# A change to a kernel

A Trainium2 kernel in Tile for eight cores. Each change is traced through the code before it is run; then its result is given, and at the end why.

## The inputs

From the reference program:

~~~python
kernel_name = 'mk_perceiver_d1_seqx_r8_101271'
~~~

The reference program's inputs, by name, type and shape, before any split over the cores:

~~~text
x: bfloat16 [2, 128, 256]
ctx_2048: bfloat16 [2, 2048, 256]
L0_xattn_Wq: bfloat16 [256, 256]
L0_xattn_Wk: bfloat16 [256, 256]
L0_xattn_Wv: bfloat16 [256, 256]
L0_attn_W_qkv: bfloat16 [256, 768]
L0_attn_b_qkv: bfloat16 [768]
L0_attn_W_out: bfloat16 [256, 256]
L0_attn_b_out: bfloat16 [256]
L0_ffn_gate_w: bfloat16 [64, 256]
L0_ffn_w_gate_up: bfloat16 [64, 352, 256]
L0_ffn_w_down: bfloat16 [64, 256, 176]
L0_ffn_ws_gate_up: bfloat16 [704, 256]
L0_ffn_ws_down: bfloat16 [256, 352]
~~~

## The kernel

This version passes the check below.

~~~python
import math
import concourse.bass as bass
from concourse import mybir
from concourse.bass import MemoryType
from concourse.masks import make_identity
from contextlib import ExitStack
BF = mybir.dt.bfloat16
F32 = mybir.dt.float32
ACT = mybir.ActivationFunctionType
ALU = mybir.AluOpType
AX = mybir.AxisListType
ET = mybir.EngineType
HG = ("core_b", "hbm")
ALL8 = ("core_a", "core_b", "hbm")
def input_shard_spec():
    return {
        "x": ("core_a", None, None),
        "ctx_2048": ("core_a", None, None),
        "L0_xattn_Wk": (HG, None),
        "L0_xattn_Wv": (HG, None),
        "L0_attn_W_qkv": (None, HG),
        "L0_attn_b_qkv": (HG,),
        "L0_ffn_w_gate_up": (ALL8, None, None),
        "L0_ffn_w_down": (ALL8, None, None),
        "L0_ffn_ws_down": (None, ALL8),
    }
def bc(ap, axis, n):
    ap = ap.unsqueeze(axis)
    shape = list(ap.shape)
    shape[axis] = n
    return ap.to_broadcast(shape)
def kernel(tc, ins, outs):
    with ExitStack() as es:
        _kernel(tc, ins, outs, es)
def _kernel(tc, ins, outs, es):
    nc = tc.nc
    full = lambda h: h[tuple(slice(None) for _ in h.shape)]
    ins = {n: full(h) for n, h in ins.items()}
    out = full(outs[0])
    x_d, ctx_d = ins["x"], ins["ctx_2048"]
    groups = [list(range(8))]
    cst = es.enter_context(tc.tile_pool(name="cst", bufs=1))
    wrk = es.enter_context(tc.tile_pool(name="wrk", bufs=2))
    region = tc.manual_schedule(engines={ET.PE, ET.Activation, ET.DVE, ET.SP, ET.Pool})
    region.__enter__()
    xs = cst.tile([128, 256], BF, name="xs")
    wkv = cst.tile([128, 256], BF, name="wkv")
    wq = cst.tile([128, 2, 256], BF, name="wq")
    ctx = cst.tile([128, 16, 256], BF, name="ctx")
    starts, chunks = [0, 2, 4, 8, 12], [2, 2, 4, 4, 4]
    def load_ctx(c):
        s, n = starts[c], chunks[c]
        nc.sync.dma_start(
            out=ctx[:, s : s + n, :],
            in_=ctx_d[0, s * 128 : (s + n) * 128, :].rearrange("(p n) d -> p n d", n=n),
        )
    nc.scalar.dma_start(out=wq[:], in_=ins["L0_xattn_Wq"].rearrange("(o p) d -> p o d", p=128))
    nc.scalar.preload_act_table_set("natural_log_exp_and_others")
    nc.sync.dma_start(out=xs[:], in_=x_d[0])
    nc.sync.dma_start(out=wkv[0:64, :], in_=ins["L0_xattn_Wk"])
    nc.sync.dma_start(out=wkv[64:128, :], in_=ins["L0_xattn_Wv"])
    for c in range(5):
        load_ctx(c)
    ps = es.enter_context(tc.tile_pool(name="ps", bufs=1, space=MemoryType.PSUM))
    cnt = [0, 0, 0]
    def bk(b, shape, dt=F32):
        cnt[0] += 1
        return ps.tile(shape, dt, name=f"b{b}_{cnt[0]}", offset=2048 * b, bufs=1)
    def ps_s():
        cnt[1] += 1
        return bk(2 * ((cnt[1] + 1) % 2), [128, 2, 512])
    def ps_tr(shape, dt=BF):
        cnt[2] += 1
        return bk(4 + cnt[2] % 2, shape, dt)
    def ps_pj(shape):
        return bk(6, shape)
    ones = cst.tile([128, 128], BF, name="ones")
    nc.vector.memset(ones[:], 1.0)
    eps5 = cst.tile([128, 1], F32, name="eps5")
    nc.vector.memset(eps5[:], 1e-5)
    eps6 = cst.tile([128, 1], F32, name="eps6")
    nc.vector.memset(eps6[:], 1e-6)
    pid = nc.vector.partition_id()
    grp = pid % 4
    bat = pid // 4
    idf = cst.tile([128, 128], F32, name="idf")
    make_identity(nc, idf[:])
    idb = cst.tile([128, 128], BF, name="idb")
    nc.vector.tensor_copy(idb[:], idf[:])
    acc = bk(7, [128, 2, 128])
    def warm(n):
        for _ in range(n):
            nc.tensor.matmul(
                acc[:, 0, :], lhsT=ones[:], rhs=ones[:], start=True, stop=True, skip_group_check=True
            )
    warm(22)
    wgu_d = ins["L0_ffn_w_gate_up"]
    gu = cst.tile([128, 2, 11, 256], BF, name="gu")
    wd = cst.tile([128, 2, 8, 176], BF, name="wd")
    wqkv = cst.tile([128, 2, 192], BF, name="wqkv")
    wout = cst.tile([64, 4, 256], BF, name="wout")
    bout = cst.tile([128, 256], BF, name="bout")
    brow = cst.tile([1, 192], BF, name="brow")
    gw = cst.tile([64, 256], BF, name="gw")
    sgu = cst.tile([44, 2, 256], BF, name="sgu")
    sd = cst.tile([128, 2, 44], BF, name="sd")
    nc.sync.dma_start(out=wqkv[:], in_=ins["L0_attn_W_qkv"].rearrange("(k p) n -> p k n", p=128))
    nc.sync.dma_start(out=brow[:], in_=ins["L0_attn_b_qkv"].unsqueeze(0))
    for s in range(2):
        nc.sync.dma_start(
            out=gu[:, s], in_=wgu_d[:, s * 176 : (s + 1) * 176, :].rearrange("e (j i) d -> e j i d", i=11)
        )
    nc.sync.dma_start(out=wout[:], in_=ins["L0_attn_W_out"].rearrange("(g p) n -> p g n", p=64))
    nc.sync.dma_start(out=bout[:], in_=ins["L0_attn_b_out"].partition_broadcast(128))
    nc.sync.dma_start(out=gw[:], in_=ins["L0_ffn_gate_w"])
    for hh in range(2):
        nc.sync.dma_start(
            out=wd[:, hh], in_=ins["L0_ffn_w_down"][:, hh * 128 : (hh + 1) * 128, :].rearrange("e p f -> p e f")
        )
    wsg = ins["L0_ffn_ws_gate_up"].rearrange("(s f) d -> f s d", s=2)
    nc.sync.dma_start(out=sgu[:], in_=wsg[bass.ds(nc.sync.partition_id() * 44, 44), :, :])
    nc.sync.dma_start(out=sd[:], in_=ins["L0_ffn_ws_down"].rearrange("(k p) f -> p k f", p=128))
    vaug = cst.tile([128, 16, 8, 32], BF, name="vaug")
    for v in range(4):
        nc.gpsimd.memset(vaug[:, 4 * v : 4 * v + 4], 0.0)
        nc.gpsimd.memset(vaug[:, 4 * v : 4 * v + 4, :, 8:9], 1.0)
    vs = cst.tile([128, 4, 17], BF, name="vs")
    mpad = cst.tile([128, 4, 32], BF, name="mpad")
    wqk = cst.tile([128, 2, 2, 4, 32], BF, name="wqk")
    bpad = cst.tile([1, 2, 4, 32], BF, name="bpad")
    qmask = cst.tile([128, 4], F32, name="qmask")
    nc.vector.tensor_reduce(
        qmask[:], idf[:].rearrange("p (c h d) -> p h c d", c=4, h=4), axis=AX.XY, op=ALU.add
    )
    st1 = wrk.tile([128, 6], F32, name="st1")
    mv1 = wrk.tile([128, 2], F32, name="mv1")
    nc.vector.bn_stats(st1[:], xs[:])
    nc.vector.bn_aggr(mv1[:], st1[:])
    xc = wrk.tile([128, 256], BF, name="xc")
    nc.vector.tensor_scalar(xc[:], xs[:], mv1[:, 0:1], None, op0=ALU.subtract)
    epsq = wrk.tile([128, 1], F32, name="epsq")
    nc.vector.tensor_scalar(epsq[:], mv1[:, 1:2], 1e-5, 1e-6, op0=ALU.add, op1=ALU.mult)
    def cp(eng, o, i):
        nc.vector.tensor_copy(o, i) if eng == "v" else nc.scalar.copy(o, i)
    kT = cst.tile([128, 8, 128], BF, name="kT")
    U = [dict() for _ in range(5)]
    def stepA(u, eng="v"):
        s, n = starts[u], chunks[u]
        ptr = ps_tr([128, n, 2, 128])
        for t in range(n):
            for k in range(2):
                nc.tensor.transpose(ptr[:, t, k, :], ctx[:, s + t, k * 128 : (k + 1) * 128], idb[:])
        cT = wrk.tile([128, 4, 2, 128], BF, name="cT")
        nc.vector.tensor_copy(cT[:, 0:n], ptr[:])
        U[u]["cT"] = cT
    def stepB(u, pk):
        n, cT = chunks[u], U[u]["cT"]
        for t in range(n):
            for k in range(2):
                nc.tensor.matmul(pk[:, t, :], lhsT=cT[:, t, k, :], rhs=wkvT[:, k, :], start=(k == 0), stop=(k == 1))
        U[u]["pk"] = pk
    def kview(t, n, s):
        return t.rearrange("p n (h d s) -> p (n h) d s", h=8, s=2)[:, :, :, s]
    def stepB2(u):
        n = chunks[u]
        kv = wrk.tile([128, 4, 128], BF, name="kv")
        nc.vector.tensor_copy(kv[:, 0:n], U[u]["pk"][:, 0:n])
        U[u]["kv"] = kv
    def stepC(u):
        s, n = starts[u], chunks[u]
        kv = U[u]["kv"][:, 0:n]
        ksq = wrk.tile([128, 32, 8], F32, name="ksq")
        nc.gpsimd.tensor_tensor(ksq[:, 0 : 8 * n], kview(kv, n, 0), kview(kv, n, 0), op=ALU.mult)
        nc.gpsimd.tensor_copy(vaug[:, s : s + n, :, 0:8].rearrange("p n h d -> p (n h) d"), kview(kv, n, 1))
        U[u]["ksq"] = ksq
    def stepD(u):
        n = chunks[u]
        ssk = wrk.tile([128, 32], F32, name="ssk", bufs=5)
        nc.vector.tensor_reduce(ssk[:, 0 : 8 * n], U[u]["ksq"][:, 0 : 8 * n], axis=AX.X, op=ALU.add)
        U[u]["ssk"] = ssk
    def stepE(u):
        m = 8 * chunks[u]
        lnk = wrk.tile([128, 32], F32, name="lnk")
        nc.scalar.activation(lnk[:, 0:m], U[u]["ssk"][:, 0:m], ACT.Ln, bias=eps6[:], scale=0.125)
        rk = wrk.tile([128, 32], F32, name="rk", bufs=5)
        nc.scalar.activation(rk[:, 0:m], lnk[:, 0:m], ACT.Exp, scale=-0.5)
        U[u]["rk"] = rk
    def stepF(u, src):
        m = 8 * chunks[u]
        kh = wrk.tile([128, 32, 8], BF, name="kh", bufs=5)
        nc.vector.tensor_tensor(kh[:, 0:m], src, bc(U[u]["rk"][:, 0:m], 2, 8), op=ALU.mult)
        U[u]["kh"] = kh
    def stepG(u):
        s, n = starts[u], chunks[u]
        pkt = ps_tr([128, n // 2, 128])
        khf = U[u]["kh"][:].rearrange("p a d -> p (a d)")
        for t in range(n // 2):
            nc.tensor.transpose(pkt[:, t, :], khf[:, t * 128 : (t + 1) * 128], idb[:])
        nc.vector.tensor_copy(kT[:, s // 2 : (s + n) // 2, :], pkt[:])
    def lnk(u):
        m = 8 * chunks[u]
        U[u]["lnk"] = wrk.tile([128, 32], F32, name="lnk")
        nc.scalar.activation(U[u]["lnk"][:, 0:m], U[u]["ssk"][:, 0:m], ACT.Ln, bias=eps6[:], scale=0.125)
    def rk(u):
        m = 8 * chunks[u]
        U[u]["rk"] = wrk.tile([128, 32], F32, name="rk", bufs=5)
        nc.scalar.activation(U[u]["rk"][:, 0:m], U[u]["lnk"][:, 0:m], ACT.Exp, scale=-0.5)
    wqT = cst.tile([128, 2, 2, 32], BF, name="wqT")
    pwq = [bk(0, [128, 2, 128], BF), bk(3, [128, 2, 128], BF)]
    for k in range(2):
        for o in range(2):
            nc.tensor.transpose(pwq[k][:, o, :], wq[:, o, k * 128 : (k + 1) * 128], idb[:])
    pxc = bk(1, [128, 2, 128], BF)
    for k in range(2):
        nc.tensor.transpose(pxc[:, k, :], xc[:, k * 128 : (k + 1) * 128], idb[:])
    p = bk(4, [128, 2, 128], BF)
    for k in range(2):
        nc.tensor.transpose(p[:, k, :], wkv[:, k * 128 : (k + 1) * 128], idb[:])
    for k in range(2):
        nc.vector.tensor_copy(wqT[:, k], pwq[k][:, :, bass.ds(grp * 32, 32)])
    xcT = cst.tile([128, 2, 128], BF, name="xcT")
    nc.vector.tensor_copy(xcT[:], pxc[:])
    wkvT = cst.tile([128, 2, 128], BF, name="wkvT")
    nc.scalar.copy(wkvT[:], p[:])
    warm(3)
    pq = bk(1, [128, 64])
    for k in range(2):
        nc.tensor.matmul(
            pq[:], lhsT=xcT[:, k, :], rhs=wqT[:, k].rearrange("p o c -> p (o c)"), start=(k == 0), stop=(k == 1)
        )
    sq = wrk.tile([128, 64], F32, name="sq")
    nc.scalar.activation(sq[:], pq[:], ACT.Square)
    ssq = wrk.tile([128, 8], F32, name="ssq")
    nc.vector.tensor_reduce(ssq[:], sq[:].rearrange("p (h d) -> p h d", d=8), axis=AX.X, op=ALU.add)
    stepA(0)
    lnq = wrk.tile([128, 8], F32, name="lnq")
    nc.scalar.activation(lnq[:], ssq[:], ACT.Ln, bias=epsq[:], scale=0.125)
    rq = wrk.tile([128, 8], F32, name="rq")
    nc.scalar.activation(rq[:], lnq[:], ACT.Exp, scale=-0.5)
    stepA(1)
    warm(3)
    pk0 = bk(2, [128, 2, 128])
    stepB(0, pk0)
    qh = wrk.tile([128, 2, 8, 8], BF, name="qh")
    for c in range(2):
        nc.vector.tensor_tensor(qh[:, c], pq[:].rearrange("p (h d) -> p h d", d=8), bc(rq[:], 2, 8), op=ALU.mult)
    pk1 = bk(6, [128, 2, 128])
    for u, pk in ((0, pk0), (1, pk1)):
        if u:
            stepB(1, pk1)
        ksq_ = wrk.tile([128, 32, 8], F32, name="ksq")
        nc.scalar.activation(ksq_[:, 0:16], kview(pk[:], 2, 0), ACT.Square)
        U[u]["ksq"] = ksq_
        stepD(u)
    pqT = [bk(0, [128, 128], BF), bk(3, [128, 128], BF)]
    for c in range(2):
        nc.tensor.transpose(pqT[c][:], qh[:].rearrange("p c h d -> p (c h d)"), idb[:])
    lnk(0)
    rk(0)
    lnk(1)
    qbd = cst.tile([128, 4, 128], BF, name="qbd")
    qbdf = qbd[:].rearrange("p h q -> p (h q)")
    def mask(h):
        if h % 2 == 0:
            nc.vector.tensor_scalar(qbd[:, h, :], pqT[0][:], qmask[:, h : h + 1], None, op0=ALU.mult)
        else:
            nc.scalar.mul(qbd[:, h, :], pqT[1][:], qmask[:, h : h + 1])
    mask(0)
    mask(1)
    rk(1)
    mask(2)
    mask(3)
    stepF(0, kview(pk0[:], 2, 0))
    nc.scalar.copy(vaug[:, 0:2, :, 0:8].rearrange("p n h d -> p (n h) d"), kview(pk0[:], 2, 1))
    ptr2 = ps_tr([128, 4, 2, 128])
    for i in range(4):
        for k in range(2):
            nc.tensor.transpose(ptr2[:, i, k, :], ctx[:, 4 + i, k * 128 : (k + 1) * 128], idb[:])
    warm(8)
    U[2]["cT"] = wrk.tile([128, 4, 2, 128], BF, name="cT")
    nc.vector.tensor_copy(U[2]["cT"][:, 0:2], ptr2[:, 0:2])
    stepF(1, kview(pk1[:], 2, 0))
    nc.scalar.copy(vaug[:, 2:4, :, 0:8].rearrange("p n h d -> p (n h) d"), kview(pk1[:], 2, 1))
    pkt0 = bk(1, [128, 128], BF)
    nc.tensor.transpose(pkt0[:], U[0]["kh"][:].rearrange("p a d -> p (a d)")[:, 0:128], idb[:])
    nc.vector.tensor_copy(kT[:, 0, :], pkt0[:])
    nc.vector.tensor_copy(U[2]["cT"][:, 2:4], ptr2[:, 2:4])
    sps, pts = {}, {}
    def S(t):
        sp = ps_s()
        for j in range(2):
            r = 64 * (t % 2) + 32 * j
            nc.tensor.matmul(
                sp[:, j, :], lhsT=kT[r : r + 32, t // 2, :], rhs=qbdf[r : r + 32, :], start=True, stop=True,
                tile_position=(r, 0),
            )
        sps[t] = sp
    def E(t):
        pt = wrk.tile([128, 2, 4, 128], BF, name="p", bufs=4)
        nc.scalar.activation(pt[:].rearrange("p j h q -> p j (h q)"), sps[t][:], ACT.Exp, scale=float(8 ** -0.5))
        pts[t] = pt
    def PV(t):
        for j in range(2):
            for h in range(4):
                nc.tensor.matmul(
                    acc[32 * h : 32 * h + 32, j, :], lhsT=vaug[:, t, 4 * j + h, :], rhs=pts[t][:, j, h, :],
                    start=(t == 0 and j == 0), stop=(t == 15), tile_position=(0, 32 * h), skip_group_check=True,
                )
    guT = cst.tile([128, 2, 2, 11, 128], BF, name="guT")
    wdT = cst.tile([128, 12, 256], BF, name="wdT")
    sguT = cst.tile([128, 2, 2, 128], BF, name="sguT")
    nc.gpsimd.memset(sguT[:], 0.0)
    nc.gpsimd.memset(wdT[:, 11, :], 0.0)
    gwT = cst.tile([128, 2, 64], BF, name="gwT")
    wdf = wd[:].rearrange("p h e f -> p h (e f)")
    def trG(s, i0, n, eng):
        p = ps_tr([128, 2, 4, 128])
        for k in range(2):
            for i in range(n):
                nc.tensor.transpose(p[:, k, i, :], gu[:, s, i0 + i, k * 128 : (k + 1) * 128], idb[:])
        cp(eng, guT[:, s, :, i0 : i0 + n, :], p[:, :, 0:n, :])
    held = []
    def trD(i0, n, eng):
        p = ps_tr([128, n, 2, 128])
        for i in range(n):
            for k in range(2):
                nc.tensor.transpose(p[:, i, k, :], wdf[:, k, i0 + i :: 11], idb[:])
        held.append((wdT[:, i0 : i0 + n, :].rearrange("p i (k h) -> p i k h", k=2), p))
        if eng:
            trD_evac(eng)
    def trD_evac(eng):
        o, p = held.pop()
        cp(eng, o, p[:])
    def trS(p):
        psg = p[:, 0:176].rearrange("p (s k f) -> p s k f", s=2, k=2)
        for s in range(2):
            for k in range(2):
                nc.tensor.transpose(psg[:, s, k, :], sgu[:, s, k * 128 : (k + 1) * 128], idb[0:44, 0:44])
        psd = p[0:44, 256:512].rearrange("p (k h) -> p k h", k=2)
        for k in range(2):
            nc.tensor.transpose(psd[:, k, :], sd[:, k, :], idb[:])
        pgw = p[:, 512:640].rearrange("p (k e) -> p k e", k=2)
        for k in range(2):
            nc.tensor.transpose(pgw[:, k, :], gw[:, k * 128 : (k + 1) * 128], idb[0:64, 0:64])
        nc.scalar.copy(sguT[:, :, :, 0:44], psg)
        nc.scalar.copy(wdT[0:44, 11, :].rearrange("p (k h) -> p k h", k=2), psd)
        nc.scalar.copy(gwT[:], pgw)
    def prep(u, step):
        if step == "A":
            stepA(u)
        elif step == "B":
            pk = ps_pj([128, chunks[u], 128])
            stepB(u, pk)
        elif step == "B2":
            stepB2(u)
            stepC(u)
        elif step == "D":
            stepD(u)
        elif step == "E":
            stepE(u)
        elif step == "F":
            stepF(u, kview(U[u]["kv"][:, 0 : chunks[u]], chunks[u], 0))
        elif step == "G":
            stepG(u)
    x1 = cst.tile([128, 8, 64], BF, name="x1")
    def stepAh(u, h, part="pv"):
        s = starts[u] + 2 * h
        if "p" in part:
            ptr = U[u][f"ptr{h}"] = ps_tr([128, 2, 2, 128])
            for t in range(2):
                for k in range(2):
                    nc.tensor.transpose(ptr[:, t, k, :], ctx[:, s + t, k * 128 : (k + 1) * 128], idb[:])
        if "v" in part:
            if h == 0:
                U[u]["cT"] = wrk.tile([128, 4, 2, 128], BF, name="cT")
            nc.vector.tensor_copy(U[u]["cT"][:, 2 * h : 2 * h + 2], U[u][f"ptr{h}"][:])
    def stepBh(u, h):
        if h == 0:
            U[u]["pk"] = bk(6, [128, 4, 128])
        pk, cT = U[u]["pk"], U[u]["cT"]
        for t in (2 * h, 2 * h + 1):
            for k in range(2):
                nc.tensor.matmul(pk[:, t, :], lhsT=cT[:, t, k, :], rhs=wkvT[:, k, :], start=(k == 0), stop=(k == 1))
    def stepV(u, eng):
        s, n = starts[u], chunks[u]
        eng.tensor_copy(
            vaug[:, s : s + n, :, 0:8].rearrange("p n h d -> p (n h) d"), kview(U[u]["kv"][:, 0:n], n, 1)
        )
    def stepC2(u):
        n = chunks[u]
        ksq = wrk.tile([128, 32, 8], F32, name="ksq")
        k_ = kview(U[u]["kv"][:, 0:n], n, 0)
        nc.vector.tensor_tensor(ksq[:, 0 : 8 * n], k_, k_, op=ALU.mult)
        U[u]["ksq"] = ksq
        stepV(u, nc.gpsimd)
    gq = []
    for s_ in range(2):
        for i in range(11):
            gq.append((s_, i))
    def trW(n, eng="v"):
        blks = [gq.pop(0) for _ in range(n)]
        p = ps_tr([128, n, 2, 128])
        for a, (s, i) in enumerate(blks):
            for k in range(2):
                nc.tensor.transpose(p[:, a, k, :], gu[:, s, i, k * 128 : (k + 1) * 128], idb[:])
        if all(b[0] == blks[0][0] for b in blks):
            s, i = blks[0]
            cp(eng, guT[:, s, :, i : i + n, :].rearrange("p k i c -> p i k c"), p[:])
        else:
            for a, (s, i) in enumerate(blks):
                cp(eng, guT[:, s, :, i, :], p[:, a])
    stepG(1)
    S(0)
    U[2]["pk"] = bk(6, [128, 4, 128])
    stepB(2, U[2]["pk"])
    S(1)
    warm(4)
    region.__exit__(None, None, None)
    es.enter_context(tc.manual_schedule(engines={ET.PE, ET.Activation, ET.DVE, ET.SP}))
    def sq2():
        ksq = wrk.tile([128, 32, 8], F32, name="ksq")
        U[2]["kk"] = kk = wrk.tile([128, 32, 8], BF, name="kk")
        nc.vector.tensor_copy(kk[:], kview(U[2]["pk"][:], 4, 0))
        nc.vector.tensor_tensor(ksq[:], kk[:], kk[:], op=ALU.mult)
        U[2]["ksq"] = ksq
        stepD(2)
        nc.vector.tensor_copy(
            vaug[:, 4:8, :, 0:8].rearrange("p n h d -> p (n h) d"), kview(U[2]["pk"][:], 4, 1)
        )
    def slotF(u):
        stepF(u, kview(U[u]["kv"][:], 4, 0))
    def kvsq(u):
        stepB2(u)
        stepC2(u)
        stepD(u)
    pre = {
        2: lambda: stepG(2),
        6: lambda: stepG(3),
        10: lambda: stepG(4),
    }
    post = {
        0: lambda: (sq2(), stepAh(3, 0)),
        1: lambda: (stepE(2), stepF(2, U[2]["kk"][:]), stepAh(3, 1), trW(2)),
        2: lambda: stepBh(3, 0),
        3: lambda: (stepBh(3, 1), kvsq(3), trW(2)),
        5: lambda: (stepAh(4, 0), stepAh(4, 1), stepE(3), slotF(3)),
        7: lambda: (stepBh(4, 0), stepBh(4, 1), kvsq(4)),
        9: lambda: (stepE(4), slotF(4), trW(2), trW(2)),
        11: lambda: (trW(2), trW(2)),
        13: lambda: (trW(2), trW(2), consts()),
        14: lambda: trW(2),
    }
    dr = es.enter_context(tc.tile_pool(name="dr", bufs=1, space=MemoryType.DRAM))
    def norm_check():
        z = wrk.tile([128, 136], F32, name="z")
        c = 0
        for s_, r_, m in [(U[u]["ssk"], U[u]["rk"], 8 * chunks[u]) for u in range(5)] + [(ssq, rq, 8)]:
            nc.gpsimd.tensor_tensor(z[:, c : c + m], s_[:, 0:m], r_[:, 0:m], op=ALU.mult)
            nc.gpsimd.tensor_tensor(z[:, c : c + m], z[:, c : c + m], r_[:, 0:m], op=ALU.mult)
            c += m
        nc.gpsimd.tensor_scalar(z[:], z[:], 16.0, None, op0=ALU.is_gt)
        nc.gpsimd.tensor_tensor(z[:, 0:8], z[:, 0:8], z[:, 128:136], op=ALU.add)
        for m in (64, 32, 16, 8, 4, 2, 1):
            nc.gpsimd.tensor_tensor(z[:, 0:m], z[:, 0:m], z[:, m : 2 * m], op=ALU.add)
        zm = wrk.tile([1, 1], F32, name="zm")
        nc.gpsimd.tensor_reduce(zm[:], z[:, 0:1], axis=AX.C, op=ALU.add)
        bad = wrk.tile([1, 1], mybir.dt.int32, name="bad")
        nc.gpsimd.tensor_scalar(bad[:], zm[:, 0:1], 0.0, None, op0=ALU.is_gt)
        return nc.values_load(bad[:], engines=[ET.Pool], min_val=0, max_val=1)
    xown = cst.tile([128, 2, 32], BF, name="xown")
    selx = cst.tile([128, 16], BF, name="selx")
    def consts():
        nc.vector.tensor_copy(selx[:], idb[:, bass.ds(pid * 16, 16)])
        nc.vector.tensor_copy(xown[:], xs[:].rearrange("p (j c) -> p j c", j=2)[:, :, bass.ds(grp * 32, 32)])
        with nc.allow_low_precision(reason="0/1 mask"):
            nc.vector.tensor_reduce(selr[:], idf[:].rearrange("p (r a) -> p a r", r=8), axis=AX.X, op=ALU.add)
    selr = cst.tile([128, 16], BF, name="selr")
    for t in range(16):
        E(t)
        if t in pre:
            pre[t]()
        if t + 2 < 16:
            S(t + 2)
        if t == 15:
            trW(2)
            PV(15)
        elif t % 2 == 0:
            if t:
                PV(t - 1)
            PV(t)
        if t in post:
            post[t]()
        if t == 10:
            cc1_ctx = tc.collective(replica_groups=groups, shared_outs=[x1[:]], sems=1)
            cc1 = cc1_ctx.__enter__()
            unsafe = norm_check()
            nc.gpsimd.memset(vs[:], 1.0)
            nc.gpsimd.memset(mpad[:], 0.0)
            nc.gpsimd.memset(bpad[:], 0.0)
            w4 = wqkv[:].rearrange("p k (h c) -> p k h c", c=48)
            for s in range(2):
                for k in range(2):
                    nc.gpsimd.tensor_copy(wqk[:, s, k], w4[:, k, :, 16 * s : 16 * s + 32])
            for s in range(2):
                nc.gpsimd.tensor_copy(
                    bpad[:, s, :, 0:16], brow[:].rearrange("p (h c) -> p h c", c=48)[:, :, 16 * s : 16 * s + 16]
                )
    def max_attention():
        g = nc.gpsimd
        qd = dr.tile([64, 128], BF, name="qd")
        md = dr.tile([8, 16, 128], F32, name="md")
        me = dr.tile([8, 128], F32, name="me")
        nd = dr.tile([8, 9, 128], F32, name="nd")
        for o in range(2):
            for h in range(4):
                r = 32 * o + 8 * h
                g.dma_start(out=qd[r : r + 8, :], in_=qbd[r : r + 8, h, :])
        qB = cst.tile([128, 64, 128], BF, name="qB")
        g.dma_start(out=qB[:].rearrange("p c q -> p (c q)"), in_=qd[:].flatten().partition_broadcast(128))
        kall = cst.tile([128, 16, 8, 8], BF, name="kall")
        for u in range(5):
            s, n = starts[u], chunks[u]
            g.tensor_copy(kall[:, s : s + n], U[u]["kh"][:, 0 : 8 * n].rearrange("p (t h) d -> p t h d", h=8))
        base = cst.tile([128, 1], F32, name="base")
        g.memset(base[:], math.exp(8 ** -0.5))
        pr = cst.tile([128, 5, 16, 128], F32, name="pr")
        m16 = cst.tile([16, 16, 128], F32, name="m16")
        m1 = cst.tile([1, 128], F32, name="m1")
        mb = cst.tile([128, 128], F32, name="mb")
        n1 = cst.tile([1, 9, 128], F32, name="n1")
        sc = pr[:, 4]
        for h in range(8):
            for e in range(2):
                g.tensor_tensor(
                    pr[:, 0:4], bc(kall[:, :, h, 4 * e : 4 * e + 4].rearrange("p t d -> p d t"), 3, 128),
                    bc(qB[:, 8 * h + 4 * e : 8 * h + 4 * e + 4, :], 2, 16), op=ALU.mult,
                )
                g.tensor_tensor(pr[:, 0:2], pr[:, 0:2], pr[:, 2:4], op=ALU.add)
                if e:
                    g.tensor_tensor(sc, sc, pr[:, 0], op=ALU.add)
                    g.tensor_tensor(sc, sc, pr[:, 1], op=ALU.add)
                else:
                    g.tensor_tensor(sc, pr[:, 0], pr[:, 1], op=ALU.add)
            g.tensor_reduce(m16[0:1], sc, axis=AX.C, op=ALU.max)
            g.dma_start(out=md[h : h + 1], in_=m16[0:1])
            g.dma_start(out=m16[:, 0, :], in_=md[h])
            g.tensor_reduce(m1[:], m16[:, 0, :], axis=AX.C, op=ALU.max)
            g.dma_start(out=me[h : h + 1, :], in_=m1[:])
            g.dma_start(out=mb[:], in_=me[h, :].partition_broadcast(128))
            g.tensor_tensor(sc, sc, bc(mb[:], 1, 16), op=ALU.subtract)
            scf = sc.rearrange("p t q -> p (t q)")
            g.tensor_tensor(scf, base[:].to_broadcast([128, 2048]), scf, op=ALU.pow)
            for e in range(2):
                g.tensor_tensor(
                    pr[:, 0:4], bc(vaug[:, :, h, 4 * e : 4 * e + 4].rearrange("p t d -> p d t"), 3, 128),
                    bc(sc, 1, 4), op=ALU.mult,
                )
                w = 4 + e
                for n in (8, 4, 2, 1):
                    g.tensor_tensor(pr[:, 0:w, 0:n], pr[:, 0:w, 0:n], pr[:, 0:w, n : 2 * n], op=ALU.add)
                g.tensor_reduce(n1[:, 4 * e : 4 * e + w], pr[:, 0:w, 0], axis=AX.C, op=ALU.add)
            g.dma_start(out=nd[h : h + 1], in_=n1[:])
        num = cst.tile([128, 8, 9], F32, name="num")
        g.dma_start(out=num[:], in_=nd[:].rearrange("h d q -> q h d"))
        neg = cst.tile([128, 1], F32, name="neg")
        g.memset(neg[:], -1.0)
        g.tensor_tensor(num[:, :, 8], num[:, :, 8], neg[:].to_broadcast([128, 8]), op=ALU.pow)
        g.tensor_tensor(num[:, :, 0:8], num[:, :, 0:8], bc(num[:, :, 8], 2, 8), op=ALU.mult)
        g.tensor_tensor(
            mine[:].rearrange("p j (h d) -> p j h d", d=8), num[:, :, 0:8].rearrange("p (j h) d -> p j h d", j=2),
            xown[:].rearrange("p j (h d) -> p j h d", d=8), op=ALU.add,
        )
    accs = wrk.tile([128, 2, 128], F32, name="accs")
    po = bk(6, [128, 2, 4, 32])
    def warmb(b, n):
        t = bk(b, [128, 128])
        for _ in range(n):
            nc.tensor.matmul(t[:], lhsT=ones[:], rhs=ones[:], start=True, stop=True)
    warmb(0, 6)
    for j in range(2):
        nc.scalar.copy(accs[:, j, :], acc[:, j, :])
        nc.tensor.transpose(po[:, j].rearrange("p h d -> p (h d)"), accs[:, j, :], idf[:])
    rden = wrk.tile([128, 2, 4], F32, name="rden")
    nc.vector.reciprocal(rden[:], po[:, :, :, 8])
    o1 = wrk.tile([128, 2, 4, 8], F32, name="o1")
    nc.vector.tensor_tensor(
        o1[:].rearrange("p j h d -> p (j h) d"), po[:, :, :, 0:8].rearrange("p j h d -> p (j h) d"),
        bc(rden[:].rearrange("p j h -> p (j h)"), 2, 8), op=ALU.mult,
    )
    mine = wrk.tile([128, 2, 32], BF, name="mine")
    nc.vector.tensor_tensor(
        mine[:], o1[:].rearrange("p j h d -> p j (h d)"),
        xown[:], op=ALU.add,
    )
    with tc.If(unsafe != 0):
        max_attention()
    (recv,) = cc1.sems
    inc = cc1.remote_dma_broadcast_einops(
        x1[:], mine[:].rearrange("p j c -> p (j c)"), remote_sem=recv, repeat="R p f -> S p R f"
    )
    cc1.wait_inc(recv, inc, acquire=[x1[:]])
    cc1_ctx.__exit__(None, None, None)
    pb = bk(7, [128, 2])
    for s in range(2):
        nc.tensor.matmul(
            pb[:, s : s + 1], lhsT=bpad[:, s].rearrange("p h c -> p (h c)"), rhs=ones[0:1, 0:1], start=True, stop=True
        )
    trW(len(gq), "v")
    trD(0, 2, "s")
    trD(2, 2, "v")
    trD(4, 2, "s")
    bqkv = cst.tile([128, 2], F32, name="bqkv")
    nc.scalar.copy(bqkv[:], pb[:])
    warmb(7, 12)
    at = cst.tile([64, 8, 128], BF, name="at")
    cc2_ctx = tc.collective(replica_groups=groups, shared_outs=[at[:]], sems=1)
    cc2 = cc2_ctx.__enter__()
    def rstd_of(var, name):
        ln = wrk.tile([128, 1], F32, name="ln_" + name)
        nc.scalar.activation(ln[:], var, ACT.Ln, bias=eps5[:])
        r = wrk.tile([128, 1], F32, name="r_" + name)
        nc.scalar.activation(r[:], ln[:], ACT.Exp, scale=-0.5)
        return r
    x1o = x1[:, bass.ds(bat * 4, 4), :]
    st2 = wrk.tile([128, 6], F32, name="st2")
    nc.vector.bn_stats(st2[:], x1o)
    mv2 = wrk.tile([128, 2], F32, name="mv2")
    nc.vector.bn_aggr(mv2[:], st2[:])
    r2 = rstd_of(mv2[:, 1:2], "2")
    xn = wrk.tile([128, 2, 4, 32], BF, name="xn")
    nc.vector.tensor_scalar(
        xn[:].rearrange("p j g c -> p g j c"), x1o.rearrange("p g (j c) -> p g j c", j=2),
        mv2[:, 0:1], r2[:], op0=ALU.subtract, op1=ALU.mult,
    )
    trD(6, 2, "s")
    xnf = xn[:].rearrange("p j g c -> p (j g c)")
    p = bk(6, [128, 2, 128], BF)
    for k in range(2):
        nc.tensor.transpose(p[:, k, :], xnf[:, k * 128 : (k + 1) * 128], idb[:])
    xnT = wrk.tile([128, 2, 128], BF, name="xnT")
    nc.vector.tensor_copy(xnT[:], p[:])
    warmb(7, 5)
    pqs = bk(4, [128, 128])
    pks = bk(5, [128, 128])
    pvs = bk(6, [128, 64])
    w4 = wqkv[:].rearrange("p k (h c) -> p k h c", c=48)
    b4 = brow[:].rearrange("p (h c) -> p h c", c=48)
    nc.tensor.matmul(pvs[:], lhsT=ones[0:1, :], rhs=b4[:, :, 32:48], start=True, stop=False)
    for k in range(2):
        nc.tensor.matmul(pqs[:], lhsT=wqk[:, 0, k].rearrange("p h c -> p (h c)"), rhs=xnT[:, k, :], start=(k == 0), stop=(k == 1))
    for k in range(2):
        nc.tensor.matmul(pks[:], lhsT=wqk[:, 1, k].rearrange("p h c -> p (h c)"), rhs=xnT[:, k, :], start=(k == 0), stop=(k == 1))
    for k in range(2):
        nc.tensor.matmul(pvs[:], lhsT=xnT[:, k, :], rhs=w4[:, k, :, 32:48], start=False, stop=(k == 1))
    qsT = wrk.tile([128, 128], BF, name="qsT")
    nc.vector.tensor_scalar(qsT[:], pqs[:], bqkv[:, 0:1], None, op0=ALU.add)
    ksT = wrk.tile([128, 128], BF, name="ksT")
    nc.scalar.activation(ksT[:], pks[:], ACT.Identity, bias=bqkv[:, 1:2])
    nc.scalar.copy(vs[:, :, 0:16], pvs[:].rearrange("p (h d) -> p h d", d=16))
    warmb(7, 6)
    sq_, ss = [], []
    for hp in range(2):
        s = bk(2 * hp, [128, 2, 512])
        sq_.append(s)
        for u in range(2):
            r = 32 * (2 * hp + u)
            nc.tensor.matmul(s[:, u, 0:128], lhsT=qsT[r : r + 16, :], rhs=ksT[r : r + 16, :], start=True, stop=True, tile_position=(r, 0))
    for hp in range(2):
        nc.vector.tensor_reduce(mpad[:, 2 * hp : 2 * hp + 2, 0:1], sq_[hp][:, :, 0:128], axis=AX.X, op=ALU.max, negate=True)
    for hp in range(2):
        s = bk(4 + 2 * hp, [128, 2, 512])
        ss.append(s)
        for u in range(2):
            r = 32 * (2 * hp + u)
            nc.tensor.matmul(s[:, u, 0:128], lhsT=ksT[r : r + 16, :], rhs=qsT[r : r + 16, :], start=True, stop=False, tile_position=(r, 0))
    warmb(1, 6)
    pm = bk(0, [128, 128], BF)
    nc.tensor.transpose(pm[:], mpad[:].rearrange("p h c -> p (h c)"), idb[:])
    mT = wrk.tile([128, 128], BF, name="mT")
    nc.vector.tensor_copy(mT[:], pm[:])
    px = [bk(2, [128, 256]), bk(3, [128, 256])]
    def px_init(b):
        nc.tensor.matmul(
            px[b][:], lhsT=idb[:], rhs=x1[:, 4 * b : 4 * b + 4, :].rearrange("p g (j c) -> p j g c", j=2),
            start=True, stop=False,
        )
        nc.tensor.matmul(px[b][:], lhsT=idb[:], rhs=bout[:], start=False, stop=False)
    px_init(0)
    warmb(1, 2)
    pt = wrk.tile([128, 4, 128], BF, name="pt")
    for hp in range(2):
        for u in range(2):
            r = 32 * (2 * hp + u)
            nc.tensor.matmul(ss[hp][:, u, 0:128], lhsT=ones[r : r + 1, :], rhs=mT[r : r + 1, :], start=False, stop=True, tile_position=(r, 0))
        nc.scalar.activation(pt[:, 2 * hp : 2 * hp + 2, :], ss[hp][:, :, 0:128], ACT.Exp, scale=0.25)
    px_init(1)
    warmb(1, 2)
    pa = bk(0, [128, 4, 17])
    for h in range(4):
        nc.tensor.matmul(pa[:, h, :], lhsT=pt[:, h, :], rhs=vs[:, h, :], start=True, stop=True)
    rs = wrk.tile([128, 4], F32, name="rs")
    nc.vector.reciprocal(rs[:], pa[:, :, 16])
    ao = wrk.tile([128, 4, 16], BF, name="ao")
    nc.vector.tensor_tensor(ao[:], pa[:, :, 0:16], bc(rs[:], 2, 16), op=ALU.mult)
    warmb(1, 4)
    pao = bk(6, [64, 128], BF)
    nc.tensor.transpose(pao[:], ao[:].rearrange("p h d -> p (h d)"), idb[:])
    mine2 = wrk.tile([64, 128], BF, name="mine2")
    nc.vector.tensor_copy(mine2[:], pao[:])
    (recv,) = cc2.sems
    inc = cc2.remote_dma_broadcast_einops(at[:], mine2[:], remote_sem=recv, repeat="R p f -> S p R f")
    cc2.wait_inc(recv, inc, acquire=[at[:]])
    cc2_ctx.__exit__(None, None, None)
    trD(8, 3, "v")
    trS(bk(7, [128, 1024], BF))
    warmb(1, 14)
    rv = cst.tile([128, 512], BF, name="rv")
    cc3_ctx = tc.collective(replica_groups=groups, shared_outs=[rv[:]], sems=1)
    cc3 = cc3_ctx.__enter__()
    for b in range(2):
        for g in range(4):
            nc.tensor.matmul(px[b][:], lhsT=at[:, 4 * b + g, :], rhs=wout[:, g, :], start=False, stop=(g == 3))
    xT = cst.tile([128, 2, 256], BF, name="xT")
    mv3 = cst.tile([128, 2, 2], F32, name="mv3")
    xn3 = cst.tile([128, 2, 256], BF, name="xn3")
    r3 = []
    for b in range(2):
        st3 = wrk.tile([128, 6], F32, name="st3")
        nc.vector.bn_stats(st3[:], px[b][:])
        nc.vector.bn_aggr(mv3[:, b, :], st3[:])
        r3.append(rstd_of(mv3[:, b, 1:2], "3"))
    nc.scalar.preload_act_table_set("silu_and_others")
    for b in range(2):
        nc.vector.tensor_scalar(
            xn3[:, b, :], px[b][:], mv3[:, b, 0:1], r3[b][:], op0=ALU.subtract, op1=ALU.mult
        )
    x2 = cst.tile([128, 2, 256], F32, name="x2")
    for b in range(2):
        nc.scalar.copy(x2[:, b, :], px[b][:])
    pl = [bk(0, [128, 64]), bk(1, [128, 64])]
    warmb(1, 18)
    for b in range(2):
        pxt = bk(6 + b, [128, 2, 128], BF)
        for k in range(2):
            nc.tensor.transpose(pxt[:, k, :], xn3[:, b, k * 128 : (k + 1) * 128], idb[:])
        nc.vector.tensor_copy(xT[:, :, b * 128 : (b + 1) * 128], pxt[:])
        if b == 0:
            warmb(1, 3)
    def PL(b):
        for k in range(2):
            nc.tensor.matmul(
                pl[b][:], lhsT=xT[:, k, b * 128 : (b + 1) * 128], rhs=gwT[:, k, :], start=(k == 0), stop=(k == 1)
            )
    top = wrk.tile([128, 2, 8], F32, name="top")
    ntop = wrk.tile([128, 2], F32, name="ntop")
    th = wrk.tile([128, 2, 64], F32, name="th")
    ex = wrk.tile([128, 2, 64], F32, name="ex")
    s64 = wrk.tile([128, 2], F32, name="s64")
    s6 = wrk.tile([128, 2], F32, name="s6")
    w = wrk.tile([128, 2, 64], F32, name="w")
    hall = cst.tile([128, 12, 256], BF, name="hall")
    gus, sgs = {}, {}
    pairs = [[11, 0], [1, 2], [3, 4], [5, 6], [7, 8], [9, 10]]
    def GU(n, bs=slice(0, 256), gs=(0, 1)):
        if n not in gus:
            gus[n] = bk([4, 6, 2][n % 3], [128, 2, 2, 256])
        for g in gs:
            for a, i in enumerate(pairs[n]):
                for k in range(2):
                    lhsT = guT[:, g, k, i, :] if i < 11 else sguT[:, g, k, :]
                    nc.tensor.matmul(gus[n][:, g, a, bs], lhsT=lhsT, rhs=xT[:, k, bs], start=(k == 0), stop=(k == 1))
    def SI(n):
        sgs[n] = wrk.tile([128, 2, 256], BF, name="sg", bufs=3)
        nc.scalar.activation(sgs[n][:], gus[n][:, 0], ACT.Silu)
    us = {}
    def CU(n):
        us[n] = wrk.tile([128, 2, 256], BF, name="u", bufs=3)
        nc.scalar.copy(us[n][:], gus[n][:, 1])
    def HU(n):
        i = pairs[n][0]
        if n:
            nc.vector.tensor_tensor(hall[:, i : i + 2, :], sgs[n][:], us[n][:], op=ALU.mult)
        else:
            for a, i in enumerate(pairs[0]):
                nc.vector.tensor_tensor(hall[:, i, :], sgs[0][:, a], us[0][:, a], op=ALU.mult)
    def HC(n):
        i, q = (pairs[n][0], 2) if n else (0, 1)
        nc.vector.tensor_tensor(hall[:, i : i + q, :], hall[:, i : i + q, :], bc(comb[:], 1, q), op=ALU.mult)
    PL(0)
    GU(0, slice(0, 128), (0,))
    PL(1)
    GU(0, slice(0, 128), (1,))
    GU(0, slice(128, 256))
    for b in range(2):
        nc.vector.max(top[:, b, :], pl[b][:])
    nc.vector.tensor_scalar(ntop[:], top[:, :, 0], -0.5, None, op0=ALU.mult)
    for b in range(2):
        nc.scalar.activation(th[:, b, :], pl[b][:], ACT.Tanh, bias=ntop[:, b : b + 1], scale=0.5)
    ys_ = []
    def DN(n):
        for i, b in [(i, b) for i in pairs[n] for b in range(2)] if n < 5 else [(i, b) for b in range(2) for i in pairs[n]]:
                nc.tensor.matmul(
                    ys_[b][:], lhsT=hall[:, i, b * 128 : (b + 1) * 128], rhs=wdT[:, i, :],
                    start=(i == 11), stop=(i == 10),
                )
    nth = wrk.tile([128, 2, 64], F32, name="nth")
    nc.vector.tensor_scalar(nth[:], th[:], -1.0, 1.0, op0=ALU.mult, op1=ALU.add)
    nc.vector.reciprocal(nth[:], nth[:])
    for b in range(2):
        nc.vector.scalar_tensor_tensor(
            ex[:, b, :], th[:, b, :], 1.0, nth[:, b, :], op0=ALU.add, op1=ALU.mult, accum_out=s64[:, b : b + 1]
        )
    for b in range(2):
        nc.vector.scalar_tensor_tensor(
            w[:, b, :], pl[b][:], top[:, b, 5:6], ex[:, b, :], op0=ALU.is_ge, op1=ALU.mult, accum_out=s6[:, b : b + 1]
        )
    den = wrk.tile([128, 2], F32, name="den")
    nc.vector.scalar_tensor_tensor(den[:], s64[:], 1e-20, s6[:], op0=ALU.mult, op1=ALU.add)
    rd = wrk.tile([128, 2], F32, name="rd")
    nc.vector.reciprocal(rd[:], den[:])
    cmb = wrk.tile([128, 2, 8, 16], BF, name="cmb")
    for b in range(2):
        nc.vector.tensor_scalar(
            cmb[:, b], bc(w[:, b, bass.ds(pid * 8, 8)], 2, 16), rd[:, b : b + 1], None, op0=ALU.mult
        )
    comb = cst.tile([128, 256], BF, name="comb")
    for n in range(4):
        if n:
            GU(n)
        SI(n)
        CU(n)
    pc = bk(1, [128, 2, 128], BF)
    for b in range(2):
        nc.tensor.transpose(pc[:, b, :], cmb[:, b].rearrange("p e j -> p (e j)"), idb[:])
    HU(0)
    nc.vector.tensor_copy(comb[:], pc[:].rearrange("p b t -> p (b t)"))
    HC(0)
    for n in range(4, 6):
        GU(n)
        SI(n)
        CU(n)
    for n in range(1, 6):
        HU(n)
        HC(n)
    ys_ += [bk(0, [128, 256]), bk(1, [128, 256])]
    for n in range(6):
        DN(n)
    ys = wrk.tile([128, 2, 256], BF, name="ys")
    nc.vector.tensor_copy(ys[:, 0], ys_[0][:])
    nc.scalar.copy(ys[:, 1], ys_[1][:])
    (recv,) = cc3.sems
    inc = cc3.remote_dma_broadcast_einops(
        rv[:], ys[:].rearrange("p b h -> p (b h)"), remote_sem=recv, rearrange="R (S a) c -> S (R a) c", sizes={"a": 16}
    )
    x2s = cst.tile([128, 2, 2, 256], BF, name="x2s")
    nc.gpsimd.tensor_copy(x2s[:, 0], x2[:])
    nc.gpsimd.tensor_tensor(x2s[:, 1], x2[:], x2s[:, 0], op=ALU.subtract)
    cc3.wait_inc(recv, inc, acquire=[rv[:]])
    cc3_ctx.__exit__(None, None, None)
    fin = cst.tile([128, 512], BF, name="fin")
    cc4_ctx = tc.collective(replica_groups=groups, shared_outs=[fin[:]], sems=1)
    cc4 = cc4_ctx.__enter__()
    pr = [bk(4, [16, 256]), bk(5, [16, 256])]
    for b in range(2):
        for v in range(2):
            nc.tensor.matmul(pr[b][:], lhsT=selx[:], rhs=x2s[:, v, b, :], start=(v == 0), stop=False)
    warmb(2, 8)
    rsum = wrk.tile([16, 512], BF, name="rsum")
    for b in range(2):
        nc.tensor.matmul(pr[b][:], lhsT=selr[:], rhs=rv[:, 256 * b : 256 * b + 256], start=False, stop=True)
        cp("vs"[b], rsum[:, 256 * b : 256 * b + 256], pr[b][:])
    (recv,) = cc4.sems
    inc = cc4.remote_dma_broadcast_einops(fin[:], rsum[:], remote_sem=recv, repeat="R a c -> S (R a) c")
    cc4.wait_inc(recv, inc, acquire=[fin[:]])
    cc4_ctx.__exit__(None, None, None)
    nc.sync.dma_start(out=out.rearrange("b p h -> p b h"), in_=fin[:].rearrange("p (b h) -> p b h", b=2))
~~~

## The check

Each version is built for the chip and then run in the instruction-level simulator with its race detector on. The run must end, and the outputs must be finite and agree with the reference within bounds. A version can fail by a data race, a semaphore race, a deadlock, NaN or inf, wrong values, a read of memory that it has not written, or a refusal by the build. The simulator fills memory that was never written with NaN and refuses most reads of bytes that still belong to an earlier tile. Tile gives a tile its slot at its first write; tiles of one tag take their slots in the order in which the code first writes them, while other ready work may be reordered; a deadlock over slots is found when the kernel is built.

## Change 1, to the kernel above

~~~diff
--- before.py
+++ after.py
@@ -414,7 +414,8 @@
     U[2]["pk"] = bk(6, [128, 4, 128])
     stepB(2, U[2]["pk"])
     S(1)
-    warm(4)
+    stepAh(3, 0, "p")
+    stepAh(3, 1, "p")
     region.__exit__(None, None, None)
     es.enter_context(tc.manual_schedule(engines={ET.PE, ET.Activation, ET.DVE, ET.SP}))
     def sq2():
@@ -424,6 +425,8 @@
         nc.vector.tensor_tensor(ksq[:], kk[:], kk[:], op=ALU.mult)
         U[2]["ksq"] = ksq
         stepD(2)
+        stepAh(3, 0, "v")
+        stepAh(3, 1, "v")
         nc.vector.tensor_copy(
             vaug[:, 4:8, :, 0:8].rearrange("p n h d -> p (n h) d"), kview(U[2]["pk"][:], 4, 1)
         )
@@ -433,16 +436,31 @@
         stepB2(u)
         stepC2(u)
         stepD(u)
+    held_w = []
+    def trWp(n):
+        blks = [gq.pop(0) for _ in range(n)]
+        p = ps_tr([128, n, 2, 128])
+        for a, (s, i) in enumerate(blks):
+            for k in range(2):
+                nc.tensor.transpose(p[:, a, k, :], gu[:, s, i, k * 128 : (k + 1) * 128], idb[:])
+        held_w.append((blks, p))
+    def trWe(eng="v"):
+        blks, p = held_w.pop(0)
+        for a, (s, i) in enumerate(blks):
+            if all(b[0] == blks[0][0] for b in blks):
+                n = len(blks)
+                cp(eng, guT[:, s, :, i : i + n, :].rearrange("p k i c -> p i k c"), p[:])
+                break
+            cp(eng, guT[:, s, :, i, :], p[:, a])
     pre = {
-        2: lambda: stepG(2),
+        2: lambda: (stepG(2), trWe()),
         6: lambda: stepG(3),
         10: lambda: stepG(4),
     }
     post = {
-        0: lambda: (sq2(), stepAh(3, 0)),
-        1: lambda: (stepE(2), stepF(2, U[2]["kk"][:]), stepAh(3, 1), trW(2)),
-        2: lambda: stepBh(3, 0),
-        3: lambda: (stepBh(3, 1), kvsq(3), trW(2)),
+        0: lambda: sq2(),
+        1: lambda: (stepE(2), stepF(2, U[2]["kk"][:]), trWp(2)),
+        3: lambda: (stepBh(3, 0), stepBh(3, 1), kvsq(3)),
         5: lambda: (stepAh(4, 0), stepAh(4, 1), stepE(3), slotF(3)),
         7: lambda: (stepBh(4, 0), stepBh(4, 1), kvsq(4)),
         9: lambda: (stepE(4), slotF(4), trW(2), trW(2)),
~~~

### Trace

1. The diff, hunk by hunk.
 - Hunk 1: `warm(4)` (PE into `acc`, bank 7) is replaced by `stepAh(3, 0, "p")` and `stepAh(3, 1, "p")`: transposes of `ctx[:, 8:12]` into two `ps_tr` tiles (banks 4 and 5), before `region.__exit__`.
 - Hunk 2: `sq2` gains `stepAh(3, 0, "v")` and `stepAh(3, 1, "v")`: DVE copies into a new `cT` tile (pool `wrk`, 2 slots).
 - Hunk 3: adds `held_w`, `trWp` and `trWe`, a split `trW`. `pre[2]` gains `trWe()`. `post[0]` and `post[1]` lose their `stepAh` calls, and `post[1]` uses `trWp(2)`. `post[2]` goes. `post[3]` takes both `stepBh(3, ·)` and loses `trW(2)`.

2. Removed `warm(4)`. Does anything need those writes to bank 7? `PV(0)` is the first real user: for each h, j=0 has `start=(t == 0 and j == 0)` on partitions 32h to 32h+31. The Trainium skill's PSUM page says that such a first matmul clears the bits of the whole bank in its quadrant. So j=1 with start False then finds clear bits in columns 128..255 and overwrites. Stale warm data in `acc[:, 0, :]` is overwritten too. No dependence on the removed matmuls remains.

3. Banks of `ps_tr`, by `bk(4 + cnt[2] % 2, ...)`: stepA(0) is count 1, bank 5; stepA(1) 2, bank 4; `ptr2` 3, bank 5; stepG(1) 4, bank 4. The new ones: `ptr0` of chunk 3 is 5, bank 5; `ptr1` is 6, bank 4. Each is [128,2,2,128] bf16, 1024 bytes, inside one bank.

4. Can PE stall for ever with both banks held? `ptr0` needs `ptr2` finished: its last reader is `nc.vector.tensor_copy(U[2]["cT"][:, 2:4], ptr2[:, 2:4])`, written earlier. `ptr1` needs stepG(1)'s `kT` copy, also earlier on DVE. Neither copy needs any later PE work. The next `ps_tr` user after them is `trWp(2)` in `post[1]`. Between stand E(0), S(2), PV(0), `sq2`, E(1), S(3), stepE(2) and stepF(2). `sq2` holds both evacuations, so both banks are freed by DVE work earlier than `trWp`.

5. Does DVE in `sq2` wait on PE work that waits on DVE? The PE order is stepG(1), S(0), stepB(2), S(1), `ptr0`, `ptr1`, then S(2). S(2) reuses banks 0 and 1 and waits for E(0) on ACT, which needs only S(0). The DVE copies need only `ptr0` and `ptr1`, which need `ctx` chunk 3, loaded by `load_ctx(3)` on the sync queue near the top. No cycle closes.

6. Names: `U[u][f"ptr{h}"]` is set in the "p" call and read in the "v" call. In `stepAh`, `"p" in "p"` is true and `"v" in "p"` false, so the `cT` tile is created only in `if h == 0` of the "v" part; h=1 then writes its second half, `cT[:, 2:4]`. All four blocks are present before `stepBh(3, 0)`.

7. `cT` slots, in first-write order: u0 slot 0, u1 slot 1, u2 slot 0, u3 slot 1, u4 slot 0. u3 displaces u1, read last by `stepB(1, pk1)`, long before. u4 in `post[5]` displaces u2, read by `stepB(2, ...)` before the loop. u3 is read by `stepBh` in `post[3]`, ahead of u4, and nothing later asks for its slot. Closed.

8. Crossing `region.__exit__`: `ptr0` and `ptr1` are written under the first schedule and read under the second. Tile tracks dependencies by tile access history, so the read remains ordered after the write. Nothing printed releases a PSUM tile there, as the pool `ps` is entered on `es`.

9. Bank 6: `U[2]["pk"]` is read by the `kk` copy and the `vaug` copy, both in `sq2` at t=0. `stepBh(3, 0)` at t=3 takes `bk(6, [128, 4, 128])`, after both. The `vaug` copy now comes after the two evacuations on DVE. Is it still before its consumer? `vaug[:, 4:8]` is first read by PV(4) at t=4, well after. `stepBh` issues blocks 0, 1 then 2, 3, and `kvsq(3)` follows, so `stepB2(3)` reads four finished blocks.

10. Chunk 3 downstream: `kvsq(3)` at t=3 makes `kv`, `ksq`, `ssk`; `stepE(3), slotF(3)` run at t=5; `stepG(3)` at t=6 precedes `S(8)`, which reads `kT[:, 4]`. stepG(3) writes `kT[:, 4:6]`. In order.

11. `trWp` and `trWe`: `trWp(2)` at t=1 pops (0,0) and (0,1), count 7, bank 5. At t=2 `pre[2]` runs `stepG(2)`, count 8, bank 4. Could stepG(2) need bank 5 while `p` is held? The parity says bank 4, whose holder `ptr1` was evacuated in `sq2`. Then `trWe()` pops the held pair and copies to `guT[:, 0, :, 0:2, :]` as `p i k c`, shape [128,2,2,128], equal to `p[:]`; `break` ends the loop. `held_w` is filled in `post[1]`, before `pre[2]`. Then `post[5]`: stepAh(4,0) count 9, bank 5, after `trWe`; stepAh(4,1) 10, bank 4; stepG(3) 11, bank 5. All are evacuated in their own call.

12. `stepG(2)` reads `U[2]["kh"]`, written by `stepF(2, U[2]["kk"][:])` in `post[1]`, before t=2. `S(4)` comes after `pre[2]`, so `kT[:, 2]` exists by then.

13. The count of `gq`: 22 blocks. Pops are 2 (t=1), 4 (t=9), 4 (t=11), 4 (t=13), 2 (t=14), 2 (t=15) = 18. `trW(len(gq), "v")` now takes 4 instead of 2: [128,4,2,128] bf16 = 2048 bytes, exactly one bank. These are s=1, i=7..10, so the single-copy branch applies. The mixed pair (0,10),(1,0) lies at indices 10 and 11, popped together at t=13, and takes the per-block branch. Every `guT` block is written before `GU`.

14. One `ps_tr` call fewer flips the later parity. Does that put a held transpose under `pqs`, `pks` or `ss` in banks 4 and 5? All remaining `trW` and `trD` calls pass an engine and evacuate at once, so no tile is still waiting for a reader when `bk(4)` or `bk(5)` is taken. Only waits shift.

15. Operands: the transposes are bf16 into bf16 PSUM through `idb`, with pairs in aligned words; DVE reads PSUM and writes SBUF bf16. The Trainium skill's PSUM page allows such reads by VectorE. PE writing one bank while DVE reads the other meets no collision; reuse of the same bank follows the release.

16. Weighing: no open fault. The riskiest new access is the pair of transposes that holds banks 4 and 5 at once across the region boundary; it is closed by `stepAh(3, 0, "v")` and `stepAh(3, 1, "v")` in `sq2`, ahead of the next `ps_tr` call in `trWp(2)`. The forecast is that the version passes.

Verdict before the run: it passes the check (chance of passing: 93 in 100).

### Result

The version passed the check.

## Why change 1 passed

A near version deadlocked:

~~~text
concourse.bass_interp.DeadlockException: Deadlock detected!
Tile b5_25_409 (needed by I-410, InstMatmult from kernel.py::198) is waiting for a slot of tag 'offset=10240 bytes=2048 bufs=1 align_bytes=32' of pool 'ps' (bufs=1); all of that tag's slots are held by b5_23_397.
If the tiles on a line above must be live at the same time, raise bufs= for their tag or give some of them another tag.
If tiles on the same bytes must be live at the same time, give one of them other bytes, for example with offset= or a larger ring window.
Core 0, ins I-411, InstMatmult from kernel.py::198 deadlocked waiting for instruction I-410, InstMatmult from kernel.py::198 to start in instruction I-411
[cut]
~~~

From that version to this one:

~~~diff
--- before.py
+++ after.py
@@ -454,5 +454,5 @@
             cp(eng, guT[:, s, :, i, :], p[:, a])
     pre = {
-        2: lambda: (stepG(2), trWe(), trWe()),
+        2: lambda: (stepG(2), trWe()),
         6: lambda: stepG(3),
         10: lambda: stepG(4),
@@ -460,5 +460,5 @@
     post = {
         0: lambda: sq2(),
-        1: lambda: (stepE(2), stepF(2, U[2]["kk"][:]), trWp(2), trWp(2)),
+        1: lambda: (stepE(2), stepF(2, U[2]["kk"][:]), trWp(2)),
         3: lambda: (stepBh(3, 0), stepBh(3, 1), kvsq(3)),
         5: lambda: (stepAh(4, 0), stepAh(4, 1), stepE(3), slotF(3)),
~~~

The easiest place to break was `pre[2]`, where `stepG(2)` takes a transpose bank while a `trWp` tile is still unevacuated. `ps_tr` picks the bank by `4 + cnt[2] % 2`, and each bank has one slot (`bufs=1`).

In this version `trWp(2)` is call 7 (bank 5). `stepG(2)` is call 8 (bank 4), whose earlier holder was copied out by `stepAh(3, 1, "v")` in `sq2`. So its transposes start, its `kT` copy finishes, and `trWe()` then frees bank 5. The single `trWp(2)` in `post[1]` keeps this right.

The near version had two `trWp(2)`: calls 7 and 8 filled banks 5 and 4, and `stepG(2)` became call 9, bank 5 again. Counting `bk` calls by hand gives `b5_23` for the first `trWp` tile and `b5_25` for `pkt` of `stepG(2)`, which matches the message: `b5_25_409` waits while `b5_23_397` holds the slot. The freeing copy in `trWe()` stood behind `stepG(2)`'s own copy on the Vector engine, which waited for the blocked transposes, so the cycle closed.

The rule, from the code and the message: a one-slot bank must be released by work that does not stand behind its next taker.

On a chip. No chip run of this version is shown, and a pass in the simulator leaves that open.

The trace in hindsight. A detail of step 14 slips, as the `trW(2)` calls pass no engine and take the default `eng="v"`, which still evacuates at once. Step 11 decided it: it asked whether `stepG(2)` could need bank 5 while the `trWp` tile is held, and answered with count 8, bank 4. The near version shows that one more `trWp` call would have made the answer yes. Its counts recompute: calls 5 to 11 of `ps_tr`, and 18 pops of `gq` leaving 4 blocks, 2048 bytes. Step 16 ranked the pair of held transposes across the region boundary as riskiest; that is a true hold, but step 11's parity was the narrower margin. Step 8 rested on tile access history across the region's exit; the pass settles that for the simulator.

To carry over. When a transpose is split from its evacuation over alternating one-slot PSUM banks, count the allocator calls between the two halves, and check that no call on the same bank comes before the evacuation in the evacuating engine's order.
